# A change to a kernel

A Trainium2 kernel in Tile for eight cores. Each change is traced through the code before it is run; then its result is given, and at the end why.

## The inputs

From the reference program:

~~~python
kernel_name = 'mk_audio_tower_d1_tok_audfeat2048_r4_778e33'
~~~

The reference program's inputs, by name, type and shape, before any split over the cores:

~~~text
x: bfloat16 [64, 125, 64]
L0_tok_W: bfloat16 [1024, 512]
L0_tok_b: bfloat16 [512]
L0_tok_g1: bfloat16 [1024]
L0_tok_b1: bfloat16 [1024]
L0_tok_g2: bfloat16 [512]
L0_tok_b2: bfloat16 [512]
L0_attn_w_gate: bfloat16 [2816, 512]
L0_attn_g_gate: bfloat16 [512]
L0_attn_w_down: bfloat16 [512, 1408]
L0_attn_g_down: bfloat16 [1408]
L0_ffn_router_w: bfloat16 [32, 512]
L0_ffn_w_gate: bfloat16 [32, 512, 192]
L0_ffn_w_up: bfloat16 [32, 512, 192]
L0_ffn_w_down: bfloat16 [32, 192, 512]
~~~

## The kernel

This version passes the check below. Lines that stand in the diff are not repeated here, as marked.

~~~python
import concourse.bass as bass
from concourse import mybir
from concourse.kernels.custom_comms.mesh import (
    tile_mesh_allgather_device,
    tile_mesh_alltoall_device,
    tile_mesh_reducescatter_device,
)
G = [list(range(8))]
A = mybir.AluOpType
AF = mybir.ActivationFunctionType
X = mybir.AxisListType.X
BF = mybir.dt.bfloat16
F16 = mybir.dt.float16
F32 = mybir.dt.float32
E = mybir.EngineType
MAGIC = 12582912.0
OFF = 1536.0
ALL = ("core_a", "core_b", "hbm")
def input_shard_spec():
    return {
        "x": (ALL, None, None),
        "L0_attn_w_down": (ALL, None),
        "L0_attn_g_down": (ALL,),
        "L0_ffn_w_gate": (ALL, None, None),
        "L0_ffn_w_up": (ALL, None, None),
        "L0_ffn_w_down": (ALL, None, None),
    }
def kernel(tc, ins, outs):
    nc = tc.nc
    out = outs[0]
    pid = nc.sync.partition_id()
    T = 56
    with (
        tc.sbuf_pool(name="sb", bufs=1) as sb,
        tc.sbuf_pool(name="wk", bufs=2) as wk,
        tc.psum_pool(name="ps", bufs=2) as pp,
        tc.manual_schedule(engines={E.PE, E.Activation, E.DVE, E.SP}),
    ):
        def ps(shape, dt, tag):
            return pp.tile(shape, dt, name="ps" + tag, tag=tag)
        idf = sb.tile([128, 128], F32, name="idf")
        nc.gpsimd.memset(idf[:], 0.0)
        nc.gpsimd.affine_select(
# ... lines 44 to 64 stand in the diff
            for j in range(2):
                nc.sync.dma_start(
                    out=wg[:, h * 2 + j, :],
                    in_=wgs[bass.ds(pid * 176 + (h * 1408 + j * 88), 88), :],
                )
        mg = sb.tile([128, 4, 4, 192], BF, name="mg")
        mu = sb.tile([128, 4, 4, 192], BF, name="mu")
        md = sb.tile([128, 6, 512], BF, name="md")
        def load_expert(w, n, e, after=None):
            i = nc.sync.dma_start(out=w[:, e], in_=ins[n][e].rearrange("(p k) i -> p k i", k=4))
            if after is not None:
                wait_for(i, after)
        def wait_for(i, after):
            tc.add_manual_dep(i.ins, after.ins.name, mybir.DependencyInfo(mybir.DependencyClass.Sync, mybir.DependencyReason.DATA), reason="dma order")
# ... lines 79 to 91 stand in the diff
                                pattern=[[-4, 8]], channel_multiplier=1)
        nc.gpsimd.affine_select(out=own[:], in_=own[:], compare_op=A.is_ge, fill=0.0, base=3,
                                pattern=[[4, 8]], channel_multiplier=-1)
        lm = sb.tile([32, 8, 4], F32, name="lm")
# ... lines 96 to 103 stand in the diff
        nc.vector.memset(e6[:], 1e-6)
        e5 = sb.tile([128, 1], F32, name="e5")
        nc.vector.memset(e5[:], 1e-5)
        e11 = sb.tile([128, 1], F32, name="e11")
        nc.vector.memset(e11[:], 1e-11)
        poff = sb.tile([128, 1], F32, name="poff")
        nc.vector.memset(poff[:], OFF)
        moff = sb.tile([128, 1], F32, name="moff")
        nc.vector.memset(moff[:], -OFF)
        oneb = sb.tile([128, 1], BF, name="oneb")
        nc.vector.memset(oneb[:], 1.0)
        wnum = sb.tile([128, 2], F32, name="wnum")
        nc.vector.memset(wnum[:, 0:1], 1.0 / (2816 * 512))
        nc.vector.memset(wnum[:, 1:2], 1.0 / (512 * 1408))
        idh = sb.tile([128, 128], F16, name="idh")
        xq = sb.tile([128, 4 * T + 2], BF, name="xq")
# ... lines 120 to 131 stand in the diff
        nc.scalar.activation(out=m3[:, 0:1], in_=ms[:, 1:2], func=AF.Ln, bias=e6[0:T])
        nc.scalar.activation(out=m3[:, 0:1], in_=m3[:, 0:1], func=AF.Exp, scale=0.5)
        gbf = sb.tile([128, 2, 8], F32, name="gbf")
        nc.vector.tensor_copy(out=gbf[:], in_=gb1[:])
        hi = sb.tile([128, 8, 58], BF, name="hi")
        lo = sb.tile([128, 8, T], BF, name="lo")
        xg = sb.tile([128, 8, T], F32, name="xg")
        nc.vector.tensor_copy(out=hi[:, :, 56:58], in_=gb1[:].rearrange("p a k -> p k a"))
        for i in range(2):
            s4 = slice(4 * i, 4 * i + 4)
            nc.vector.tensor_tensor(out=xg[:, s4], in0=xps[:, s4], in1=gbf[:, 0, s4].unsqueeze(2).to_broadcast([128, 4, T]), op=A.mult)
            nc.vector.tensor_copy(out=hi[:, s4, 0:T], in_=xg[:, s4])
            nc.vector.tensor_tensor(out=lo[:, s4], in0=xg[:, s4], in1=hi[:, s4, 0:T], op=A.subtract)
        dg1 = sb.tile([T, 3, T], F32, name="dg1")
        nc.vector.tensor_scalar(out=m3[:, 1:2], in0=ms[:, 1:2], scalar1=1e-6, scalar2=1e-6, op0=A.add, op1=A.mult)
# ... lines 147 to 164 stand in the diff
                    nc.tensor.matmul(yp[:, k, :], w_, hi[:, kk, :], start=(kk == 0 and k == 0), stop=False)
                    nc.tensor.matmul(yp[:, k, 0:T], w_, lo[:, kk, :], start=False, stop=False)
                else:
                    nc.tensor.matmul(yp[:, k, 0:T], w_, lo[:, kk, :], start=False, stop=False)
                    nc.tensor.matmul(yp[:, k, :], w_, hi[:, kk, :], start=False, stop=(k == 3))
        def bc4(ap):
            return ap.unsqueeze(1).to_broadcast([128, 4, T])
        def bct(ap):
            return ap.unsqueeze(2).to_broadcast([128, 4, T])
        def mean4(src, tag):
            m_ = ps([128, T], F32, tag)
            for k in range(4):
                nc.tensor.matmul(m_[:], onm[:], src[:, k, :], start=(k == 0), stop=(k == 3))
# ... lines 178 to 215 stand in the diff
        q2 = sb.tile([128, 4, T], BF, name="q2")
        nc.scalar.activation(out=q2[:], in_=c2[:], func=AF.Square)
        c2b = sb.tile([128, 4, T], BF, name="c2b")
        nc.vector.tensor_copy(out=c2b[:], in_=c2[:])
        Ap = ps([128, T], F32, "D")
        for k in range(4):
            nc.tensor.matmul(Ap[:], G2[:, k, :], c2b[:, k, :], start=(k == 0), stop=(k == 3))
        vt2 = ps([T, 1], F32, "A")
# ... lines 224 to 238 stand in the diff
        nc.scalar.activation(out=r2[:], in_=r2[:], func=AF.Exp, scale=-0.5)
# ... lines 240 to 271 stand in the diff
        nc.gpsimd.tensor_tensor(out=h[:], in0=cg[:], in1=bc4(r2[:]), op=A.mult)
        nc.gpsimd.tensor_tensor(out=h[:], in0=h[:], in1=bct(b2f), op=A.add)
        mx = sb.tile([128, T], F32, name="mx")
        nc.vector.tensor_reduce(out=mx[:], in_=u3[:].rearrange("p k t -> p t k"), op=A.max, axis=X, apply_absolute_value=True)
        vv = sb.tile([T, 1], F32, name="vv")
        nc.vector.scalar_tensor_tensor(out=vv[:], in0=D2[:], scalar=r2t[:], in1=DBs[:], op0=A.mult, op1=A.add)
        nc.vector.scalar_tensor_tensor(out=vv[:], in0=vv[:], scalar=r2t[:], in1=B2[0:T], op0=A.mult, op1=A.add)
        nc.scalar.activation(out=vv[:], in_=vv[:], func=AF.Ln, scale=1.0 + 1e-6, bias=e11[0:T])
        sd3 = sb.tile([T, 1], F32, name="sd3")
        nc.scalar.activation(out=sd3[:], in_=vv[:], func=AF.Exp, scale=0.5)
        rr = sb.tile([T, 1], F32, name="rr")
        nc.scalar.activation(out=rr[:], in_=vv[:], func=AF.Exp, scale=-0.5)
        mt = ps([T, 128], F32, "C")
# ... lines 285 to 290 stand in the diff
        dg = sb.tile([T, T], F32, name="dg")
        nc.vector.tensor_scalar(out=dg[:], in0=idf[0:T, 0:T], scalar1=iv[:], scalar2=127.0, op0=A.mult, op1=A.mult)
        sc = ps([128, T], F32, "D")
        nc.tensor.matmul(sc[:], onf[0:T, :], dg[:], start=True, stop=True)
        al = sb.tile([T, 1], F32, name="al")
# ... lines 296 to 301 stand in the diff
        tile_mesh_allgather_device(tc, xqa[:], xq[:], "R p f -> S p R f", replica_groups=G)
        nc.scalar.preload_act_table_set("silu_and_others")
        rwt = sb.tile([128, 4, 32], BF, name="rwt")
        p_ = ps([128, 4, 32], BF, "C")
# ... lines 306 to 326 stand in the diff
            for a in range(4):
# ... lines 328 to 336 stand in the diff
        for j in range(11):
            nc.tensor.transpose(p_[:, j, :], dq[:, j * 128:(j + 1) * 128], idh[0:64, 0:64])
# ... lines 339 to 348 stand in the diff
        wdf = wda[:].rearrange("p j r o -> p j (r o)")
        alx = sb.tile([T, 2, 4, 8, 14], BF, name="alx")
        for i in range(2):
            (nc.vector, nc.gpsimd)[i].tensor_tensor(
                out=alx[:, i], in0=idb[0:T, 0:T].rearrange("p (t l) -> p t l", t=4).unsqueeze(2).to_broadcast([T, 4, 8, 14]),
                in1=xqa[0:T, :, 224 + i].unsqueeze(1).unsqueeze(3).to_broadcast([T, 4, 8, 14]), op=A.mult)
        alp = ps([112, 4], F32, "C")
# ... lines 356 to 361 stand in the diff
                nc.tensor.matmul(gp[:], xr[:, k, t].rearrange("p r l -> p (r l)"),
                                 wgt[:, k].rearrange("p a o -> p (a o)"), start=(k == 0), stop=(k == 3))
            if t == 0:
                for t_ in range(4):
                    for i in range(2):
# ... lines 367 to 382 stand in the diff
        sq2 = sb.tile([T, 1], F32, name="sq2")
        rs2 = sb.tile([T, 1], F32, name="rs2")
        nc.scalar.preload_act_table_set("natural_log_exp_and_others")
        ssr = nc.vector.tensor_reduce(out=ss2[:], in_=st[:, :, 1], op=A.add, axis=X)
        load_expert(mg, "L0_ffn_w_gate", 3, ssr)
        load_expert(mu, "L0_ffn_w_up", 3)
        nc.sync.dma_start(
            out=md[:], in_=ins["L0_ffn_w_down"].rearrange("e i h -> (e i) h").rearrange("(t p) h -> p t h", p=128)
        )
        nc.scalar.activation(out=ss2[:], in_=ss2[:], func=AF.Ln, scale=1.0 / 1408, bias=e6[0:T])
        nc.scalar.activation(out=sq2[:], in_=ss2[:], func=AF.Exp, scale=0.5)
        nc.vector.tensor_reduce(out=am2[:], in_=st[:, :, 0], op=A.max, axis=X)
        nc.vector.scalar_tensor_tensor(out=am2[:], in0=sq2[:], scalar=1e-5, in1=am2[:], op0=A.mult, op1=A.max)
        nc.scalar.activation(out=rs2[:], in_=ss2[:], func=AF.Exp, scale=-0.5)
        iv2 = sb.tile([T, 1], F32, name="iv2")
# ... lines 398 to 404 stand in the diff
        qt_ = ps([128, 11, T], F16, "A")
        for j in range(11):
            nc.tensor.transpose(qt_[:, j, :], uq[:, j * 128:(j + 1) * 128], idh[0:T, 0:T])
        qT = sb.tile([128, 11, T], BF, name="qT")
        nc.scalar.activation(out=qT[:, 0:5], in_=qt_[:, 0:5], func=AF.Identity, bias=moff[:])
        nc.vector.tensor_scalar(out=qT[:, 5:11], in0=qt_[:, 5:11], scalar1=OFF, scalar2=None, op0=A.subtract)
        bt = ps([128, T], F32, "C")
        nc.tensor.matmul(bt[:], onf[0:T, :], dg2[:], start=True, stop=True)
        bts = sb.tile([128, T], F32, name="bts")
        nc.scalar.copy(out=bts[:], in_=bt[:])
        mgs = sb.tile([128, 2, 4, 128], BF, name="mgs")
        mus = sb.tile([128, 2, 4, 128], BF, name="mus")
        for w, ws in ((mg, mgs), (mu, mus)):
            for i in range(2):
                nc.gpsimd.tensor_copy(out=ws[:, i, :, 0:64], in_=w[:, 2 * i, :, 128:192])
                nc.gpsimd.tensor_copy(out=ws[:, i, :, 64:128], in_=w[:, 2 * i + 1, :, 0:64])
        zp = ps([128, 4, T], F32, "B")
        for k in range(4):
            for j in range(11):
                nc.tensor.matmul(zp[:, k, :], wdf[:, j, k::4], qT[:, j, :], start=(j == 0), stop=(j == 10))
        zs = sb.tile([128, 4, T], F32, name="zs")
        nc.vector.tensor_tensor(out=zs[:], in0=zp[:], in1=bc4(bts[:]), op=A.mult)
        h2 = sb.tile([128, 4, T], BF, name="h2")
        nc.vector.tensor_tensor(out=h2[:], in0=zs[:], in1=h[:], op=A.add)
        m_ = mean4(h2, "C")
        c4 = sb.tile([128, 4, T], BF, name="c4")
        nc.vector.tensor_tensor(out=c4[:], in0=h2[:], in1=bc4(m_[:]), op=A.subtract)
        xa = sb.tile([128, 8, 4, T], BF, name="xa")
        tile_mesh_allgather_device(
            tc, xa[:].rearrange("p r k t -> p r (k t)"), c4[:].rearrange("p k t -> p (k t)"),
            "R p f -> S p R f", replica_groups=G)
        lg = ps([T, 32], F32, "C")
        for k in range(4):
            nc.tensor.matmul(lg[:], c4[:, k, :], rwt[:, k, :], start=(k == 0), stop=(k == 3))
        q4 = sb.tile([128, 4, T], BF, name="q4")
        nc.scalar.activation(out=q4[:], in_=c4[:], func=AF.Square)
        vt4 = ps([T, 1], F32, "D")
        for k in range(4):
            nc.tensor.matmul(vt4[:], q4[:, k, :], onm[:, 0:1], start=(k == 0), stop=(k == 3))
        ls_ = sb.tile([T, 32], F32, name="ls_")
        nc.vector.tensor_copy(out=ls_[:], in_=lg[:])
        m8 = sb.tile([T, 8], F32, name="m8")
        nc.vector.max(out=m8[:], in_=ls_[:])
        rp = sb.tile([T, 32], F32, name="rp")
        nc.vector.match_replace(out=rp[:], in_to_replace=m8[:], in_values=ls_[:], imm_value=-1e30)
        r4 = sb.tile([T, 1], F32, name="r4")
        nc.scalar.activation(out=r4[:], in_=vt4[:], func=AF.Ln, bias=e5[0:T])
        nc.scalar.activation(out=r4[:], in_=r4[:], func=AF.Exp, scale=-0.5)
        nm = sb.tile([T, 1], F32, name="nm")
        nc.vector.tensor_scalar(out=nm[:], in0=m8[:, 0:1], scalar1=r4[:], scalar2=-1.0, op0=A.mult, op1=A.mult)
        ex = sb.tile([T, 32], F32, name="ex")
        nc.scalar.activation(out=ex[:], in_=ls_[:], func=AF.Exp, scale=r4[:], bias=nm[:])
        nc.scalar.preload_act_table_set("silu_and_others")
        sm = sb.tile([T, 1], F32, name="sm")
        we = sb.tile([T, 32], F32, name="we")
        wb = sb.tile([T, 33], BF, name="wb")
        nc.vector.tensor_copy(out=wb[:, 32:33], in_=r4[:])
        nc.vector.scalar_tensor_tensor(out=we[:], in0=rp[:], scalar=-1e29, in1=ex[:], op0=A.is_lt, op1=A.mult, accum_out=sm[:])
        nc.vector.reciprocal(out=sm[:], in_=sm[:])
        nc.vector.tensor_scalar(out=wb[:, 0:32], in0=we[:], scalar1=sm[:], scalar2=r4[:], op0=A.mult, op1=A.mult)
        wtp = ps([33, T], BF, "D")
        nc.tensor.transpose(wtp[:], wb[:], idb[0:T, 0:T])
        wt = sb.tile([33, T], BF, name="wt")
        nc.vector.tensor_copy(out=wt[:], in_=wtp[:])
        wa = sb.tile([33, 8, T], BF, name="wa")
        tile_mesh_allgather_device(tc, wa[:], wt[:], "R p f -> S p R f", replica_groups=G)
        def ecols(w, ws, t, k):
            if t % 3 == 0:
                return w[:, 2 * (t // 3), k, 0:128]
            if t % 3 == 2:
                return w[:, 2 * (t // 3) + 1, k, 64:192]
            return ws[:, t // 3, k, :]
        PARTS = ((0, 40), (40, 16))
# ... lines 478 to 487 stand in the diff
                nc.tensor.matmul(up[:], ecols(mu, mus, t, k), xa[:, :, k, lo_:lo_ + n], start=(k == 0), stop=(k == 3))
            live[p, t] = (gp, up)
        def weights(t):
# ... lines 491 to 516 stand in the diff
            rpt[p] = sb.tile([128, 8, 4 * n], BF, name=f"rpt{p}")
            for k in range(4):
                dp = ps([128, 8 * n], F32, "D")
                for t in range(6):
                    nc.tensor.matmul(dp[:], md[:, t, k::4], hT[p][:, t, :], start=(t == 0), stop=(t == 5))
                dst = acc[p][:, :, k, :]
                src = dp[:].rearrange("p (r t) -> p r t", r=8)
                if k % 2:
                    nc.vector.tensor_copy(out=dst, in_=src)
                else:
                    nc.scalar.copy(out=dst, in_=src)
            tile_mesh_alltoall_device(tc, rpt[p][:], acc[p][:].rearrange("p r k t -> p r (k t)"), replica_groups=G)
        fa = {}
        for p, (lo_, n) in enumerate(PARTS):
            fp = ps([n, 512], F32, "AB"[p])
            for k in range(4):
                nc.tensor.matmul(fp[:, k::4], h2[:, k, lo_:lo_ + n], idb[:], start=(k == 0), stop=False)
            rs = sb.tile([128, 4 * n], BF, name=f"rs{p}")
            with nc.allow_low_precision("sum of eight in fp32, stored bf16"):
                nc.vector.tensor_reduce(out=rs[:], in_=rpt[p][:].rearrange("p r f -> p f r"), op=A.add, axis=X)
            for k in range(4):
                nc.tensor.matmul(fp[:, k::4], rs[:, k * n:(k + 1) * n], idb[:], start=False, stop=(k == 3))
            ft = sb.tile([n, 512], BF, name=f"ft{p}")
            nc.vector.tensor_copy(out=ft[:, 0:256], in_=fp[:, 0:256])
            nc.scalar.copy(out=ft[:, 256:512], in_=fp[:, 256:512])
            fa[p] = sb.tile([n, 8, 512], BF, name=f"fa{p}")
            tile_mesh_allgather_device(tc, fa[p][:], ft[:], "R p f -> S p R f", replica_groups=G)
            nc.sync.dma_start(
                out=out.rearrange("b s h -> (b s) h").rearrange("(r l) h -> l r h", r=8)[lo_:lo_ + n], in_=fa[p][:])
~~~

## The check

Each version is built for the chip and then run in the instruction-level simulator with its race detector on. The run must end, and the outputs must be finite and agree with the reference within bounds. A version can fail by a data race, a semaphore race, a deadlock, NaN or inf, wrong values, a read of memory that it has not written, or a refusal by the build. The simulator fills memory that was never written with NaN and refuses most reads of bytes that still belong to an earlier tile. Tile gives a tile its slot at its first write; tiles of one tag take their slots in the order in which the code first writes them, while other ready work may be reordered; a deadlock over slots is found when the kernel is built. The race detector takes semaphore waits and drains, with what follows from them, as order. Queue order serves between TensorE's matmuls and transposes, except in the row-tile case below; on another engine it does not order a compute instruction's write after an earlier compute instruction's read, whatever the distance. It also counts as data races, when nothing orders them, two engines on one PSUM bank and 32-partition quadrant, reads included; two matmuls from different row tiles of one tiling mode into one bank and quadrant; and two Pool instructions in which different Q7 cores both read or both write the same 16 partitions, the cores being counted from each operand's start partition. A wait on an engine's compute instruction covers its earlier compute instructions. Most reads of SBUF or PSUM bytes last written under another tensor's name are refused, padding included.

## Change 1, to the kernel above

~~~diff
--- before.py
+++ after.py
@@ -44,21 +44,31 @@
             out=idf[:], in_=idf[:], compare_op=A.not_equal, fill=1.0, base=0,
             pattern=[[-1, 128]], channel_multiplier=1,
         )
+        nc.scalar.preload_act_table_set("natural_log_exp_and_others")
+        onm = sb.tile([128, 128], BF, name="onm")
+        nc.vector.memset(onm[:], 1.0 / 512)
+        wz = sb.tile([128, 512], BF, name="wz")
+        nc.vector.memset(wz[:], 0.0)
+        def warm(n):
+            w_ = ps([128, 512], F32, "D")
+            for _ in range(n):
+                nc.tensor.matmul(w_[:], onm[:], wz[:], start=True, stop=True)
         xt = sb.tile([T, 1024], BF, name="xt")
         nc.sync.dma_start(
             out=xt[:, :],
             in_=ins["x"][:, 0:112, :].rearrange("b (q t) f -> b q (t f)", q=7),
         )
         gb1 = sb.tile([128, 2, 8], BF, name="gb1")
-        nc.scalar.dma_start(out=gb1[:, 0, :], in_=ins["L0_tok_g1"].rearrange("(p k) -> p k", k=8))
-        nc.scalar.dma_start(out=gb1[:, 1, :], in_=ins["L0_tok_b1"].rearrange("(p k) -> p k", k=8))
+        nc.sync.dma_start(out=gb1[:, 0, :], in_=ins["L0_tok_g1"].rearrange("(p k) -> p k", k=8))
         W = sb.tile([128, 8, 512], BF, name="W")
         Wv = ins["L0_tok_W"].rearrange("(p k) n -> p k n", k=8)
         for i in range(4):
-            (nc.scalar, nc.sync)[i % 2].dma_start(out=W[:, 2 * i:2 * i + 2], in_=Wv[:, 2 * i:2 * i + 2])
+            nc.sync.dma_start(out=W[:, 2 * i:2 * i + 2], in_=Wv[:, 2 * i:2 * i + 2])
+            if i == 0:
+                nc.sync.dma_start(out=gb1[:, 1, :], in_=ins["L0_tok_b1"].rearrange("(p k) -> p k", k=8))
         v2 = sb.tile([128, 4, 4], BF, name="v2")
         wd = sb.tile([64, 1408], BF, name="wd")
-        nc.scalar.dma_start(out=wd[:], in_=ins["L0_attn_w_down"][:, :])
+        nc.sync.dma_start(out=wd[:], in_=ins["L0_attn_w_down"][:, :])
         wg = sb.tile([88, 4, 512], BF, name="wg")
         wgs = ins["L0_attn_w_gate"]
         for h in range(2):
@@ -79,13 +89,18 @@
         for e in range(2):
             load_expert(mg, "L0_ffn_w_gate", e)
             load_expert(mu, "L0_ffn_w_up", e)
-        nc.scalar.preload_act_table_set("natural_log_exp_and_others")
         for i, nme in enumerate(("L0_tok_b", "L0_tok_g2", "L0_tok_b2", "L0_attn_g_gate")):
             nc.gpsimd.dma_start(out=v2[:, i, :], in_=ins[nme].rearrange("(p k) -> p k", k=4))
         rw = sb.tile([32, 512], BF, name="rw")
         nc.gpsimd.dma_start(out=rw[:], in_=ins["L0_ffn_router_w"][:, :])
         gdn = sb.tile([112, 176], BF, name="gdn")
         nc.gpsimd.dma_start(out=gdn[:], in_=ins["L0_attn_g_down"].rearrange("(a n) -> a n", a=1).to_broadcast([112, 176]))
+        v2f = sb.tile([128, 4, 4], F32, name="v2f")
+        nc.gpsimd.tensor_copy(out=v2f[:], in_=v2[:])
+        bb, g2f, b2f, ggf = (v2f[:, i, :] for i in range(4))
+        G2 = sb.tile([128, 4, 128], BF, name="G2")
+        nc.gpsimd.tensor_tensor(out=G2[:], in0=onm[:].unsqueeze(1).to_broadcast([128, 4, 128]),
+                                in1=g2f.unsqueeze(2).to_broadcast([128, 4, 128]), op=A.mult)
         own = sb.tile([32, 8], F32, name="own")
         nc.gpsimd.memset(own[:], 1.0)
         nc.gpsimd.affine_select(out=own[:], in_=own[:], compare_op=A.is_ge, fill=0.0, base=0,
@@ -96,8 +111,9 @@
         nc.gpsimd.memset(lm[:], 0.0)
         nc.gpsimd.affine_select(out=lm[:], in_=lm[:], compare_op=A.not_equal, fill=1.0, base=0,
                                 pattern=[[-4, 8], [-1, 4]], channel_multiplier=1)
-        onm = sb.tile([128, 128], BF, name="onm")
-        nc.vector.memset(onm[:], 1.0 / 512)
+        sel = sb.tile([33, 7, 128], BF, name="sel")
+        nc.gpsimd.memset(sel[:], 0.0)
+        nc.gpsimd.memset(sel[32:33, 6, :], 1.0)
         onf = sb.tile([128, 128], F32, name="onf")
         nc.vector.memset(onf[:], 1.0)
         e6 = sb.tile([128, 1], F32, name="e6")
@@ -120,12 +136,15 @@
         nc.vector.memset(xq[:, 224:226], 0.0)
         idb = sb.tile([128, 128], BF, name="idb")
         nc.vector.tensor_copy(out=idb[:], in_=idf[:])
+        nc.vector.tensor_copy(out=idh[:], in_=idf[:])
         bs = sb.tile([T, 2, 6], F32, name="bs")
         for i in range(2):
             nc.vector.bn_stats(out=bs[:, i, :], in_=xt[:, i * 512:(i + 1) * 512])
+        warm(5)
         xps = ps([128, 8, T], BF, "A")
         for k in range(8):
             nc.tensor.transpose(xps[:, k, :], xt[:, k::8], idb[0:T, 0:T])
+        warm(3)
         ms = sb.tile([T, 2], F32, name="ms")
         nc.vector.bn_aggr(out=ms[:], in_=bs[:].rearrange("p a b -> p (a b)"))
         m3 = sb.tile([T, 2], F32, name="m3")
@@ -147,18 +166,13 @@
         nc.vector.tensor_scalar(out=dg1[:, 0, :], in0=idf[0:T, 0:T], scalar1=ms[:, 0:1], scalar2=-1.0, op0=A.mult, op1=A.mult)
         nc.vector.tensor_scalar(out=dg1[:, 1, :], in0=idf[0:T, 0:T], scalar1=m3[:, 0:1], scalar2=None, op0=A.mult)
         nc.vector.tensor_scalar(out=dg1[:, 2, :], in0=idf[0:T, 0:T], scalar1=m3[:, 1:2], scalar2=None, op0=A.mult)
-        bp = ps([128, 3, T], F32, "C")
-        nc.tensor.matmul(bp[:], onf[0:T, :], dg1[:], start=True, stop=True)
-        bcs = sb.tile([128, 3, T], F32, name="bcs")
-        nc.scalar.copy(out=bcs[:], in_=bp[:])
-        v2f = sb.tile([128, 4, 4], F32, name="v2f")
-        nc.vector.tensor_copy(out=v2f[:], in_=v2[:])
-        bb, g2f, b2f, ggf = (v2f[:, i, :] for i in range(4))
-        G2 = sb.tile([128, 4, 128], BF, name="G2")
-        nc.gpsimd.tensor_tensor(out=G2[:], in0=onm[:].unsqueeze(1).to_broadcast([128, 4, 128]),
-                                in1=g2f.unsqueeze(2).to_broadcast([128, 4, 128]), op=A.mult)
         yp = ps([128, 4, 58], F32, "B")
         for kk in range(8):
+            if kk == 6:
+                bp = ps([128, 3, T], F32, "C")
+                nc.tensor.matmul(bp[:], onf[0:T, :], dg1[:], start=True, stop=True)
+                bcs = sb.tile([128, 3, T], F32, name="bcs")
+                nc.scalar.copy(out=bcs[:], in_=bp[:])
             for k in range(4):
                 w_ = W[:, kk, k::4]
                 if kk < 7:
@@ -178,38 +192,32 @@
             return m_
         bm = ps([128, 4], F32, "C")
         nc.tensor.matmul(bm[:], onf[:], b2f, start=True, stop=True)
-        ls = sb.tile([32, 4], F32, name="ls")
-        nc.vector.tensor_reduce(out=ls[:], in_=lm[:].rearrange("p c l -> p l c"), op=A.add, axis=X)
-        sel = sb.tile([33, 7, 128], BF, name="sel")
-        nc.vector.tensor_scalar(out=ls[:], in0=ls[:], scalar1=own[:, bass.ds(nc.vector.partition_id(), 1)], scalar2=None, op0=A.mult)
-        nc.gpsimd.memset(sel[:], 0.0)
-        nc.gpsimd.memset(sel[32:33, 6, :], 1.0)
-        nc.gpsimd.tensor_copy(out=sel[0:32, 0:6].rearrange("p a b -> p (a b)").rearrange("p (l i) -> p l i", l=4),
-                              in_=ls[:].unsqueeze(2).to_broadcast([32, 4, 192]))
         awd = sb.tile([64, 1408], BF, name="awd")
         nc.vector.tensor_scalar(out=awd[:].bitcast(mybir.dt.uint16), in0=wd[:].bitcast(mybir.dt.uint16), scalar1=0x7FFF, scalar2=None, op0=A.bitwise_and)
         cd = sb.tile([128, 4, 2], F32, name="cd")
         nc.vector.tensor_copy(out=cd[:], in_=yp[:, :, 56:58])
-        nc.vector.tensor_tensor(out=cd[:, :, 1], in0=cd[:, :, 1], in1=bb, op=A.add)
+        nc.gpsimd.tensor_tensor(out=cd[:, :, 1], in0=cd[:, :, 1], in1=bb, op=A.add)
+        pd = sb.tile([128, 4, T], F32, name="pd")
+        nc.gpsimd.tensor_tensor(out=pd[:], in0=bc4(bcs[:, 1, :]), in1=bct(cd[:, :, 1]), op=A.mult)
         y = sb.tile([128, 4, T], F32, name="y")
-        for k in range(4):
-            nc.vector.scalar_tensor_tensor(out=y[:, k, :], in0=bcs[:, 0, :], scalar=cd[:, k, 0:1], in1=yp[:, k, 0:T], op0=A.mult, op1=A.add)
-        for k in range(4):
-            nc.vector.scalar_tensor_tensor(out=y[:, k, :], in0=bcs[:, 1, :], scalar=cd[:, k, 1:2], in1=y[:, k, :], op0=A.mult, op1=A.add)
+        nc.vector.tensor_tensor(out=y[:], in0=bc4(bcs[:, 0, :]), in1=bct(cd[:, :, 0]), op=A.mult)
+        nc.vector.tensor_tensor(out=y[:], in0=yp[:, :, 0:T], in1=y[:], op=A.add)
+        nc.vector.tensor_tensor(out=y[:], in0=y[:], in1=pd[:], op=A.add)
         yb = sb.tile([128, 4, T], BF, name="yb")
         nc.vector.tensor_copy(out=yb[:], in_=y[:])
         awg = sb.tile([88, 4, 512], BF, name="awg")
-        nc.vector.tensor_scalar(out=awg[:].bitcast(mybir.dt.uint16), in0=wg[:].bitcast(mybir.dt.uint16), scalar1=0x7FFF, scalar2=None, op0=A.bitwise_and)
+        U16 = mybir.dt.uint16
+        nc.vector.tensor_scalar(out=awg[:, 0:2].bitcast(U16), in0=wg[:, 0:2].bitcast(U16), scalar1=0x7FFF, scalar2=None, op0=A.bitwise_and)
+        j4 = sb.tile([128, 4], F32, name="j4")
         bmean = sb.tile([128, 1], F32, name="bmean")
-        nc.vector.tensor_reduce(out=bmean[:], in_=bm[:], op=A.add, axis=X)
-        nc.vector.tensor_scalar(out=bmean[:], in0=bmean[:], scalar1=1.0 / 512, scalar2=None, op0=A.mult)
+        nc.scalar.activation(out=j4[:], in_=bm[:], func=AF.Identity, scale=1.0 / 512, accum_out=bmean[:])
         b2c = sb.tile([128, 2, 4], F32, name="b2c")
-        nc.vector.tensor_scalar(out=b2c[:, 0, :], in0=b2f, scalar1=bmean[:], scalar2=None, op0=A.subtract)
-        nc.vector.tensor_tensor(out=b2c[:, 1, :], in0=b2c[:, 0, :], in1=b2c[:, 0, :], op=A.mult)
+        nc.gpsimd.tensor_scalar(out=b2c[:, 0, :], in0=b2f, scalar1=bmean[:], scalar2=None, op0=A.subtract)
+        nc.gpsimd.tensor_tensor(out=b2c[:, 1, :], in0=b2c[:, 0, :], in1=b2c[:, 0, :], op=A.mult)
         bgg = sb.tile([128, 4], F32, name="bgg")
-        nc.vector.tensor_tensor(out=bgg[:], in0=b2c[:, 0, :], in1=ggf, op=A.mult)
+        nc.gpsimd.tensor_tensor(out=bgg[:], in0=b2c[:, 0, :], in1=ggf, op=A.mult)
         b2s = sb.tile([128, 4], F32, name="b2s")
-        nc.vector.tensor_scalar(out=b2s[:], in0=b2c[:, 0, :], scalar1=2.0 / 512, scalar2=None, op0=A.mult)
+        nc.gpsimd.tensor_scalar(out=b2s[:], in0=b2c[:, 0, :], scalar1=2.0 / 512, scalar2=0.0, op0=A.mult, op1=A.add)
         m_ = mean4(yb, "C")
         c2 = sb.tile([128, 4, T], F32, name="c2")
         nc.vector.tensor_tensor(out=c2[:], in0=y[:], in1=bc4(m_[:]), op=A.subtract)
@@ -224,15 +232,16 @@
         v_ = mean4(q2, "C")
         for k in range(4):
             nc.tensor.matmul(vt2[:], q2[:, k, :], onm[:, 0:1], start=(k == 0), stop=(k == 3))
+        B2p = ps([128, 4], F32, "C")
+        nc.tensor.matmul(B2p[:], onf[:], b2c[:, 1, :], start=True, stop=True)
         pt = ps([128, 2], F32, "D")
         for j in range(11):
             nc.tensor.matmul(pt[:, 1:2], awd[:, j * 128:(j + 1) * 128], oneb[0:64, :], start=(j == 0), stop=(j == 10))
         for j in range(16):
             nc.tensor.matmul(pt[:, 0:1], awg[:, j // 4, (j % 4) * 128:(j % 4 + 1) * 128], oneb[0:88, :], start=(j == 0), stop=(j == 15))
-        B2p = ps([128, 4], F32, "C")
-        nc.tensor.matmul(B2p[:], onf[:], b2c[:, 1, :], start=True, stop=True)
         cg = sb.tile([128, 4, T], F32, name="cg")
         nc.vector.tensor_tensor(out=cg[:], in0=c2[:], in1=bct(g2f), op=A.mult)
+        nc.vector.tensor_scalar(out=awg[:, 2:4].bitcast(U16), in0=wg[:, 2:4].bitcast(U16), scalar1=0x7FFF, scalar2=None, op0=A.bitwise_and)
         r2 = sb.tile([128, T], F32, name="r2")
         nc.vector.tensor_tensor(out=r2[:], in0=v_[:], in1=bcs[:, 2, :], op=A.add)
         nc.scalar.activation(out=r2[:], in_=r2[:], func=AF.Ln)
@@ -240,32 +249,31 @@
         d3 = sb.tile([128, 4, T], F32, name="d3")
         nc.vector.tensor_tensor(out=d3[:], in0=cg[:], in1=bc4(Ap[:]), op=A.subtract)
         B2 = sb.tile([128, 1], F32, name="B2")
-        nc.vector.tensor_reduce(out=B2[:], in_=B2p[:], op=A.add, axis=X)
-        nc.vector.tensor_scalar(out=B2[:], in0=B2[:], scalar1=1.0 / 512, scalar2=None, op0=A.mult)
+        nc.scalar.activation(out=j4[:], in_=B2p[:], func=AF.Identity, scale=1.0 / 512, accum_out=B2[:])
         r2t = sb.tile([T, 1], F32, name="r2t")
         nc.vector.tensor_tensor(out=r2t[:], in0=vt2[:], in1=m3[:, 1:2], op=A.add)
         u3 = sb.tile([128, 4, T], F32, name="u3")
         nc.vector.tensor_tensor(out=u3[:], in0=d3[:], in1=bct(ggf), op=A.mult)
         nc.scalar.activation(out=r2t[:], in_=r2t[:], func=AF.Ln)
         nc.scalar.activation(out=r2t[:], in_=r2t[:], func=AF.Exp, scale=-0.5)
+        q3 = sb.tile([128, 4, T], BF, name="q3")
+        nc.scalar.activation(out=q3[:], in_=d3[:], func=AF.Square)
+        DB = ps([T, 1], F32, "A")
+        for k in range(4):
+            nc.tensor.matmul(DB[:], d3[:, k, :], b2s[:, k:k + 1], start=(k == 0), stop=(k == 3))
         part = sb.tile([128, 2], F32, name="part")
         nc.scalar.copy(out=part[:], in_=pt[:])
-        q3 = sb.tile([128, 4, T], BF, name="q3")
-        nc.scalar.activation(out=q3[:], in_=d3[:], func=AF.Square)
+        DBs = sb.tile([T, 1], F32, name="DBs")
+        nc.scalar.copy(out=DBs[:], in_=DB[:])
         pt2 = ps([128, 2], F32, "A")
         nc.tensor.matmul(pt2[:], onf[:], part[:], start=True, stop=True)
         pts = sb.tile([128, 2], F32, name="pts")
         nc.scalar.copy(out=pts[:], in_=pt2[:])
         pta = sb.tile([128, 8, 2], F32, name="pta")
         tile_mesh_allgather_device(tc, pta[:], pts[:], "R p f -> S p R f", replica_groups=G)
-        DB = ps([T, 1], F32, "A")
-        for k in range(4):
-            nc.tensor.matmul(DB[:], d3[:, k, :], b2s[:, k:k + 1], start=(k == 0), stop=(k == 3))
         D2 = ps([T, 1], F32, "D")
         for k in range(4):
             nc.tensor.matmul(D2[:], q3[:, k, :], onm[:, 0:1], start=(k == 0), stop=(k == 3))
-        DBs = sb.tile([T, 1], F32, name="DBs")
-        nc.scalar.copy(out=DBs[:], in_=DB[:])
         nc.vector.tensor_tensor(out=u3[:], in0=u3[:], in1=bc4(r2[:]), op=A.mult)
         nc.vector.tensor_tensor(out=u3[:], in0=u3[:], in1=bct(bgg[:]), op=A.add)
         h = sb.tile([128, 4, T], F32, name="h")
@@ -285,6 +293,14 @@
         nc.tensor.transpose(mt[:], mx[:], idf[:])
         am = sb.tile([T, 1], F32, name="am")
         nc.vector.tensor_reduce(out=am[:], in_=mt[:], op=A.max, axis=X)
+        sw = sb.tile([128, 2], F32, name="sw")
+        siv = sb.tile([128, 2], F32, name="siv")
+        swr = nc.vector.tensor_reduce(out=sw[:], in_=pta[:].rearrange("p r f -> p f r"), op=A.add, axis=X)
+        load_expert(mg, "L0_ffn_w_gate", 2, swr)
+        load_expert(mu, "L0_ffn_w_up", 2)
+        nc.vector.tensor_tensor(out=sw[:], in0=sw[:], in1=wnum[:], op=A.mult)
+        nc.vector.tensor_scalar(out=sw[:], in0=sw[:], scalar1=1e-5, scalar2=None, op0=A.max)
+        nc.vector.reciprocal(out=siv[:], in_=sw[:])
         nc.vector.scalar_tensor_tensor(out=am[:], in0=sd3[:], scalar=1e-5, in1=am[:], op0=A.mult, op1=A.max)
         iv = sb.tile([T, 1], F32, name="iv")
         nc.vector.reciprocal(out=iv[:], in_=am[:])
@@ -296,6 +312,9 @@
         nc.vector.tensor_scalar(out=al[:], in0=am[:], scalar1=rr[:], scalar2=1.0 / 127.0, op0=A.mult, op1=A.mult)
         nc.vector.tensor_copy(out=xq[0:T, 224:225], in_=al[:])
         nc.vector.tensor_tensor(out=xq[0:T, 225:226], in0=al[:], in1=xq[0:T, 224:225], op=A.subtract)
+        wq = sb.tile([88, 4, 512], F16, name="wq")
+        wqf = wq[:].rearrange("p a d -> p (a d)")
+        nc.vector.tensor_scalar(out=wq[:, 0:2], in0=wg[:, 0:2], scalar1=siv[0:88, 0:1], scalar2=OFF, op0=A.mult, op1=A.add)
         nc.vector.tensor_tensor(out=u3[:], in0=u3[:], in1=bc4(sc[:]), op=A.mult)
         nc.vector.tensor_scalar(out=xq[:, 0:224], in0=u3[:].rearrange("p k t -> p (k t)"), scalar1=MAGIC, scalar2=MAGIC, op0=A.add, op1=A.subtract)
         xqa = sb.tile([128, 8, 4 * T + 2], BF, name="xqa")
@@ -306,21 +325,10 @@
         for k in range(4):
             nc.tensor.transpose(p_[:, k, :], rw[:, k::4], idb[0:32, 0:32])
         nc.scalar.copy(out=rwt[:], in_=p_[:])
-        sw = sb.tile([128, 2], F32, name="sw")
-        siv = sb.tile([128, 2], F32, name="siv")
-        nc.vector.tensor_copy(out=idh[:], in_=idf[:])
-        swr = nc.vector.tensor_reduce(out=sw[:], in_=pta[:].rearrange("p r f -> p f r"), op=A.add, axis=X)
-        load_expert(mg, "L0_ffn_w_gate", 2, swr)
-        load_expert(mu, "L0_ffn_w_up", 2)
-        nc.vector.tensor_tensor(out=sw[:], in0=sw[:], in1=wnum[:], op=A.mult)
-        nc.vector.tensor_scalar(out=sw[:], in0=sw[:], scalar1=1e-5, scalar2=None, op0=A.max)
-        nc.vector.reciprocal(out=siv[:], in_=sw[:])
-        wq = sb.tile([88, 4, 512], F16, name="wq")
-        wqf = wq[:].rearrange("p a d -> p (a d)")
-        nc.vector.tensor_scalar(out=wqf, in0=wg[:].rearrange("p a d -> p (a d)"), scalar1=siv[0:88, 0:1], scalar2=OFF, op0=A.mult, op1=A.add)
-        nc.vector.tensor_scalar(out=wqf, in0=wqf, scalar1=OFF + 1, scalar2=OFF - 1, op0=A.min, op1=A.max)
+        nc.scalar.activation(out=wq[:, 2:4], in_=wg[:, 2:4], func=AF.Identity, scale=siv[0:88, 0:1], bias=poff[0:88])
+        for a in range(2):
+            nc.vector.tensor_scalar(out=wq[:, 2 * a:2 * a + 2], in0=wq[:, 2 * a:2 * a + 2], scalar1=OFF + 1, scalar2=OFF - 1, op0=A.min, op1=A.max)
         dq = sb.tile([64, 1408], F16, name="dq")
-        nc.scalar.activation(out=dq[:], in_=wd[:], func=AF.Identity, scale=siv[0:64, 1:2], bias=poff[0:64])
         wgt = sb.tile([128, 4, 4, 88], BF, name="wgt")
         for k in range(4):
             p_ = ps([128, 4, 88], F16, "D")
@@ -328,9 +336,11 @@
                 nc.tensor.transpose(p_[:, a, :], wq[:, a, k::4], idh[0:88, 0:88])
             if k % 2 == 0:
                 nc.vector.tensor_scalar(out=wgt[:, k], in0=p_[:], scalar1=OFF, scalar2=None, op0=A.subtract)
-                if k == 0:
+                if k == 2:
                     nc.vector.tensor_scalar(out=dq[:], in0=dq[:], scalar1=OFF + 1, scalar2=OFF - 1, op0=A.min, op1=A.max)
             else:
+                if k == 1:
+                    nc.scalar.activation(out=dq[:], in_=wd[:], func=AF.Identity, scale=siv[0:64, 1:2], bias=poff[0:64])
                 nc.scalar.activation(out=wgt[:, k], in_=p_[:], func=AF.Identity, bias=moff[:])
         wdt = sb.tile([128, 11, 64], BF, name="wdt")
         p_ = ps([128, 11, 64], F16, "D")
@@ -339,10 +349,7 @@
         xr = sb.tile([128, 4, 4, 8, 14], BF, name="xr")
         for k in range(4):
             src = xqa[:, :, k * T:(k + 1) * T].rearrange("p r (t l) -> p t r l", t=4)
-            if k == 3:
-                nc.scalar.copy(out=xr[:, k], in_=src)
-            else:
-                nc.vector.tensor_copy(out=xr[:, k], in_=src)
+            nc.vector.tensor_copy(out=xr[:, k], in_=src)
         nc.scalar.activation(out=wdt[:], in_=p_[:], func=AF.Identity, bias=moff[:])
         wda = sb.tile([128, 11, 8, 64], BF, name="wda")
         tile_mesh_allgather_device(tc, wda[:], wdt[:], "R p j o -> S p j R o", replica_groups=G)
@@ -356,6 +363,10 @@
         als = sb.tile([112, 4], F32, name="als")
         pay = sb.tile([112, 4, 178], BF, name="pay")
         sf = sb.tile([112, 4], F32, name="sf")
+        us = []
+        def square(t):
+            j_ = wk.tile([112, 176], BF, name="j_")
+            nc.scalar.activation(out=j_[:], in_=us[t][:], func=AF.Square, accum_out=sf[:, t:t + 1])
         for t in range(4):
             gp = ps([112, 352], F32, "AB"[t % 2])
             for k in range(4):
@@ -367,16 +378,23 @@
                         nc.tensor.matmul(alp[:, t_:t_ + 1], alx[:, i, t_].rearrange("p r l -> p (r l)"), oneb[0:T, :], start=(i == 0), stop=(i == 1))
                 nc.vector.tensor_scalar(out=als[:], in0=alp[:], scalar1=sw[0:112, 0:1], scalar2=None, op0=A.mult)
             s_ = wk.tile([112, 176], BF, name="s_")
-            u_ = wk.tile([112, 176], BF, name="u_")
-            j_ = wk.tile([112, 176], BF, name="j_")
+            u_ = sb.tile([112, 176], BF, name=f"u_{t}")
             nc.scalar.activation(out=s_[:], in_=gp[:, 0:176], func=AF.Silu, scale=als[:, t:t + 1])
             nc.vector.scalar_tensor_tensor(out=u_[:], in0=gp[:, 176:352], scalar=als[:, t:t + 1], in1=s_[:], op0=A.mult, op1=A.mult)
             nc.vector.tensor_tensor(out=pay[:, t, 0:176], in0=u_[:], in1=gdn[:], op=A.mult)
-            nc.scalar.activation(out=j_[:], in_=u_[:], func=AF.Square, accum_out=sf[:, t:t + 1])
+            us.append(u_)
+            if t:
+                square(t - 1)
             nc.vector.tensor_reduce(out=pay[:, t, 176:177], in_=pay[:, t, 0:176], op=A.max, axis=X, apply_absolute_value=True)
+        square(3)
         nc.vector.tensor_copy(out=pay[:, :, 177], in_=sf[:])
         ua = sb.tile([T, 8, 178], BF, name="ua")
         tile_mesh_alltoall_device(tc, ua[:], pay[:], "R (S p) t f -> S (t p) R f", replica_groups=G)
+        ls = sb.tile([32, 4], F32, name="ls")
+        nc.vector.tensor_reduce(out=ls[:], in_=lm[:].rearrange("p c l -> p l c"), op=A.add, axis=X)
+        nc.vector.tensor_scalar(out=ls[:], in0=ls[:], scalar1=own[:, bass.ds(nc.vector.partition_id(), 1)], scalar2=None, op0=A.mult)
+        nc.vector.tensor_copy(out=sel[0:32, 0:6].rearrange("p a b -> p (a b)").rearrange("p (l i) -> p l i", l=4),
+                              in_=ls[:].unsqueeze(2).to_broadcast([32, 4, 192]))
         st = ua[:, :, 176:178]
         am2 = sb.tile([T, 1], F32, name="am2")
         ss2 = sb.tile([T, 1], F32, name="ss2")
@@ -398,7 +416,8 @@
         nc.vector.reciprocal(out=iv2[:], in_=am2[:])
         nc.vector.tensor_scalar(out=iv2[:], in0=iv2[:], scalar1=127.0, scalar2=None, op0=A.mult)
         uq = sb.tile([T, 1408], F16, name="uq")
-        nc.vector.tensor_scalar(out=uq[:].rearrange("p (r f) -> p r f", r=8), in0=ua[:, :, 0:176], scalar1=iv2[:], scalar2=OFF, op0=A.mult, op1=A.add)
+        for i in range(2):
+            nc.vector.tensor_scalar(out=uq[:, i * 704:(i + 1) * 704].rearrange("p (r f) -> p r f", r=4), in0=ua[:, 4 * i:4 * i + 4, 0:176], scalar1=iv2[:], scalar2=OFF, op0=A.mult, op1=A.add)
         nc.vector.tensor_scalar(out=am2[:], in0=am2[:], scalar1=rs2[:], scalar2=1.0 / 127.0, op0=A.mult, op1=A.mult)
         dg2 = sb.tile([T, T], F32, name="dg2")
         nc.vector.tensor_scalar(out=dg2[:], in0=idf[0:T, 0:T], scalar1=am2[:], scalar2=sw[0:T, 1:2], op0=A.mult, op1=A.mult)
@@ -478,10 +497,10 @@
         wr = sb.tile([128, 7, 8, T], BF, name="wr")
         hT = [sb.tile([128, 6, 8 * n], BF, name=f"hT{i}") for i, (lo_, n) in enumerate(PARTS)]
         live = {}
-        def gate_up(p, t):
+        def gate_up(p, t, tg):
             lo_, n = PARTS[p]
-            gp = ps([128, 8 * n], F32, "A")
-            up = ps([128, 8 * n], F32, "B")
+            gp = ps([128, 8 * n], F32, tg[0])
+            up = ps([128, 8 * n], F32, tg[1])
             for k in range(4):
                 nc.tensor.matmul(gp[:], ecols(mg, mgs, t, k), xa[:, :, k, lo_:lo_ + n], start=(k == 0), stop=(k == 3))
             for k in range(4):
@@ -491,26 +510,37 @@
             wp = ps([128, 448], F32, "C")
             nc.tensor.matmul(wp[:], sel[:, t], wa[:].rearrange("p r t -> p (r t)"), start=True, stop=True)
             nc.scalar.copy(out=wr[:, t].rearrange("p r t -> p (r t)"), in_=wp[:])
-        def glu(p, t):
-            gp, up = live.pop((p, t))
+        v3 = lambda a: a.rearrange("p (r t) -> p r t", r=8)
+        sil = {}
+        def glu1(p, t):
             lo_, n = PARTS[p]
-            v3 = lambda a: a.rearrange("p (r t) -> p r t", r=8)
             s_ = wk.tile([128, 8 * n], BF, name=f"ms{p}")
+            nc.vector.tensor_tensor(out=v3(s_[:]), in0=v3(live[p, t][0][:]), in1=wr[:, 6, :, lo_:lo_ + n], op=A.mult)
+            nc.scalar.activation(out=s_[:], in_=s_[:], func=AF.Silu)
+            sil[p, t] = s_
+        def glu2(p, t):
+            lo_, n = PARTS[p]
             v_ = wk.tile([128, 8 * n], BF, name=f"mv{p}")
-            nc.vector.tensor_tensor(out=v3(s_[:]), in0=v3(gp[:]), in1=wr[:, 6, :, lo_:lo_ + n], op=A.mult)
-            nc.scalar.activation(out=s_[:], in_=s_[:], func=AF.Silu)
-            nc.vector.tensor_tensor(out=v3(v_[:]), in0=v3(s_[:]), in1=wr[:, t, :, lo_:lo_ + n], op=A.mult)
-            nc.vector.tensor_tensor(out=hT[p][:, t, :], in0=up[:], in1=v_[:], op=A.mult)
+            nc.vector.tensor_tensor(out=v3(v_[:]), in0=v3(sil.pop((p, t))[:]), in1=wr[:, t, :, lo_:lo_ + n], op=A.mult)
+            nc.vector.tensor_tensor(out=hT[p][:, t, :], in0=live.pop((p, t))[1][:], in1=v_[:], op=A.mult)
         order = [(p, t) for p in range(2) for t in range(6)]
+        tags = [("A", "B"), ("A", "B"), ("D", "D")] + [("A", "B")] * 9
         for i, (p, t) in enumerate(order):
-            gate_up(p, t)
-            if i == 1:
+            gate_up(p, t, tags[i])
+            if i < 2:
+                continue
+            if i == 2:
                 weights(6)
-            if 1 <= i <= 6:
-                weights(i - 1)
-            if i:
-                glu(*order[i - 1])
-        glu(1, 5)
+                weights(0)
+                glu1(*order[0])
+                weights(1)
+                glu1(*order[1])
+                glu2(*order[0])
+            if 2 <= i <= 5:
+                weights(i)
+            glu1(*order[i])
+            glu2(*order[i - 1])
+        glu2(1, 5)
         acc, rpt = {}, {}
         for p, (lo_, n) in enumerate(PARTS):
             acc[p] = sb.tile([128, 8, 4, n], BF, name=f"acc{p}")
~~~

### Trace

1. Hunks in order.
- Setup: the ACT table preload and `onm` move up; `wz` (128x512 bf16) and `warm(n)` (tag D) are new. The `gb1`, `W` and `wd` loads move to SP.
- Constants: `v2f` goes to Pool, and `v2f` and `G2` come earlier. The `sel` memsets go early. `idh` goes early. `warm(5)` and `warm(3)` surround the `xps` transposes.
- `bp`/`bcs` move inside the `kk` loop at 6.
- `cd`, `pd`, `b2c`, `bgg` and `b2s` go to Pool; `y` becomes three DVE ops; `bmean` and `B2` go to ACT through `j4`; `awg` is split.
- `B2p` precedes `pt`; `DB` precedes `pt2`.
- `sw`, `siv` and `swr` precede `iv`; `wq` is split DVE/ACT; the `dq` write moves to k==1 and its clamp to k==2; `xr` is all DVE.
- `u_` gets four names; `square` lags by one; `ls` and the `sel` fill go to DVE after the alltoall; `uq` is split.
- The expert loop gains `tags` with ("D","D"), `glu1` and `glu2`.

2. `warm`. `onm` and `wz` are written by DVE memsets before use. The output is 512 fp32 = 2048 B, one bank. Tag D starts with two `w_` tiles, then `Ap`, `pt`, `D2`, `sc`. A `w_` is never read, so its release depends only on its matmuls. All later users first write from PE in order, and `Ap` is written whole by its matmuls. The local `w_` does not clash with the loop's `w_ = W[:, kk, k::4]`.

3. Early Pool work. `v2f` reads `v2` after its four DMAs; `G2` reads `onm` (DVE) and `v2f`, all from partition 0. Names `bb, g2f, b2f, ggf` are bound before `bm` and `cd` use them. The pair `memset(sel[:])` and `memset(sel[32:33, 6, :])` deserves care: with cores counted from the start partition, partition 32 is written by core 2 and then core 0. Does anything order them? They overlap in bytes of one tile, and Tile tracks write-after-write and emits the semaphores. The overlap gives Tile the edge to place a semaphore wait between such instructions. The move puts no new writer between them.

4. `bp` at kk==6. PE has issued six `kk` trips into `yp` (tag B) and then writes `bp` (tag C), a different bank, so the open accumulation keeps its written bits. `bp` needs `dg1`, whose DVE work needs only `ms`, `m3` and `idf`. `lo` and `hi` come before it on DVE and need only `xps`. ACT's `bcs` copy follows the `m3` activations. No cycle.

5. The `y` chain. `cd` is copied from PSUM by DVE; Pool then touches only SBUF: `cd[:, :, 1]`, `bb`, `bcs`, `pd`. The PSUM page forbids GpSimd a PSUM operand, and none appears. DVE reads `cd[:, :, 0]` while Pool writes `cd[:, :, 1]`: different elements. `y = bcs0*cd0`, plus `yp`, plus `pd = bcs1*cd1` equals the old sum. Only one input, `yp`, is in PSUM. `y` in place covers identical addresses.

6. `bmean` and `B2`. ACT Identity with scale 1/512 and `accum_out` sums four columns: sum/512, as before. The activation page says identity-like functions are filler in every set, so ln/exp being active does not harm it. `j4` is written twice by ACT, a dependency Tile sees. On Pool, `b2c`, `bgg` and `b2s` have SBUF operands and a [128,1] fp32 scalar. `b2s` carries `scalar2=0.0, op1=A.add`, which changes nothing. Whether Pool's `tensor_scalar` takes `scalar2=None` for `b2c` is not settled by a printed line; nothing shown forbids it. This stays a small build risk.

7. Tags C and A. C: `bp`, `bm`, `m_`, `v_`, `B2p`, `mt`. `m_` waits on the `bcs` copy; `v_` waits on the `bm` activation, which ACT has before `q2`; `B2p` waits on DVE's `c2`; `mt` waits on `r2`. A: `xps`, `vt2`, `DB`, `pt2`. `DB` waits on `xg`; `pt2` waits on `r2t`'s add. PE order is `v_`, `vt2`, `B2p`, `pt`, `DB`, `pt2`, `D2`. `pt` needs all of `awg`; its second half sits on DVE after `cg` and waits on nothing from PE after `c2`'s mean. `DB` needs `d3` (`Ap`, already issued) and `b2s`. ACT runs `r2`, `B2`, `r2t`, `q3`, `part`, `DBs`, `pts`, each producer issued earlier. No cycle.

8. `sw` before `iv`. DVE now blocks on `pta` before `xq` is made. `pta` needs each core's `pts`, which depends on PE, ACT, Pool and earlier DVE work, not on `xq`. On SP the loads waiting on `swr` now precede the `xqa` exchange; `swr` still depends only on `pta`. The collective bodies are left out, but this ordering has no backward edge across cores.

9. `wq` and `dq`. DVE writes `wq[:, 0:2]`, ACT writes `wq[:, 2:4]` with scale `siv` and bias `poff[0:88]`, then DVE clamps both halves. Both stores round to fp16 near 1536, where spacing is 1, as the old `dq` did. Is `dq` clamped before it is written? ACT writes at k==1 and DVE clamps at k==2, after in program order. The transposes use `idh`, now written earlier. The D tiles rotate, each evacuated by DVE or ACT.

10. Gate loop. t=0: Silu and `u_0`, no square. t=1: Silu, `u_1`, square(0). t=3: square(2), and `square(3)` follows. `sf` therefore has four columns before `pay[:, :, 177]`. `s_` at t=2 needs `s_0` released by `u_0`, earlier on DVE. `u_` has its own storage, +704 B net; the other growth is small and the total cannot be formed.

11. `sel` fill and `uq`. `lm` and `own` are Pool-written. 6*128 = 768 = 4*192. DVE fills only `sel[0:32, 0:6]` after the memsets, and `weights` reads later. `uq` halves cover 0:704 and 704:1408 from ranks 0:4 and 4:8.

12. Expert loop. i=0 and 1 take both A and both B slots. i=2 takes D twice: `gp` waits for `vt4` (read by `r4`), `up` for `wtp` (copied to `wt`), both earlier. Then weights 6 and 0, glu1(0), weights 1, glu1(1), glu2(0), weights 2, glu1(2), glu2(1). Does i=3 find A and B free? Their holder was order 0, read by glu1(0) and glu2(0), both issued. i=5 needs order 3, whose glu2 ran at i=4. The `ms0` third tile in glu1(2) needs `sil` 0 released, which glu2(0) did earlier on DVE; at i=11 the same lag holds and `glu2(1, 5)` closes. `wr[:, t]` is written for t=0,1 at i=2 and t=2..5 at i=2..5, before glu2(t) at i=t+1. `dp` needs D slots freed by glu1(2) and glu2(2). 320 fp32 = 1280 B fits a bank.

13. Weighing. No certain fault appears. The riskiest access is the double D allocation at i=2, closed by the earlier reads of `vt4` and `wtp` and by `glu2(*order[1])` before the next trips. The residual risks are the Pool scalar form and unprinted totals. A pass is forecast.

Verdict before the run: it passes the check (chance of passing: 83 in 100).

### Result

The version read memory that it had not written, or went out of bounds.

~~~text
concourse.bass_interp.WorkerFailure: Worker process crashed during simulation: 1 (exit code 1), 2 (exit code 1), 3 (exit code 1), 4 (exit code 1), 5 (exit code 1), 6 (exit code 1), 7 (exit code 1), 8 (exit code 1)
Worker 1 raised RuntimeError: Attempt to read data for sbuf tensor awg_317 (id: 50) accessed memory that's uninitialized
(The other workers' errors are in this exception's `raised`, and on stderr.)
~~~

## Trying a fix

Worker 1's error names `awg_317` (id 50; both numbers are labels) and bytes never written; the other workers' errors are not shown. The change splits the old whole write of `awg`. `awg[:, 0:2]` is still written before `mean4(yb, "C")`, but `awg[:, 2:4]` is written after `cg`, below the 16 matmuls into `pt[:, 0:1]`. These read `awg[:, j // 4]`, so j = 8 to 15 read planes 2 and 3. Tile derives dependencies from code order: the later write becomes one that waits for those reads, not their producer. A repair can put that write above the j loop. Placing `cg` and the write there together keeps the split and the exact DVE order. The moved writes of `wq`, `dq`, `sel` and `wr` precede their readers.

~~~diff
--- before.py
+++ after.py
@@ -238,9 +238,9 @@
         for j in range(11):
             nc.tensor.matmul(pt[:, 1:2], awd[:, j * 128:(j + 1) * 128], oneb[0:64, :], start=(j == 0), stop=(j == 10))
-        for j in range(16):
-            nc.tensor.matmul(pt[:, 0:1], awg[:, j // 4, (j % 4) * 128:(j % 4 + 1) * 128], oneb[0:88, :], start=(j == 0), stop=(j == 15))
         cg = sb.tile([128, 4, T], F32, name="cg")
         nc.vector.tensor_tensor(out=cg[:], in0=c2[:], in1=bct(g2f), op=A.mult)
         nc.vector.tensor_scalar(out=awg[:, 2:4].bitcast(U16), in0=wg[:, 2:4].bitcast(U16), scalar1=0x7FFF, scalar2=None, op0=A.bitwise_and)
+        for j in range(16):
+            nc.tensor.matmul(pt[:, 0:1], awg[:, j // 4, (j % 4) * 128:(j % 4 + 1) * 128], oneb[0:88, :], start=(j == 0), stop=(j == 15))
         r2 = sb.tile([128, T], F32, name="r2")
         nc.vector.tensor_tensor(out=r2[:], in0=v_[:], in1=bcs[:, 2, :], op=A.add)
~~~

All four planes of `awg` are now written before the 16 matmuls in code order, so PE waits for DVE. `cg` and the write need only `c2`, `g2f` and `wg`, none from `pt`, so no cycle arises. Tiles, sizes and tag order stay as they were. The failing version had already built, which clears space and slots. What remains is a fault later in the long change that this early read hid. Chance of passing: 88 in 100.

The patched version passed the check.

The run confirms that `awg[:, 2:4]` was the only fault that the check found; no chip ran the patched version. The patch cures it: the j = 8 to 15 matmuls now have a producer to wait for. The split of `awg` stays, the order within DVE and within PE is unchanged, and nothing of the change is given up. The other hunks passed together, none alone.

## Why change 1 failed

The deciding rule comes from Tile's tracking of each tile's accesses: a read takes as producers only the writes traced before it. A write traced later can only wait for that read. Before the change, one `tensor_scalar` over all of `awg` stood above the loop and protected all 16 matmuls.

A chip would be harmed (not run): the matmuls would sum whatever SBUF held, corrupting `pt[:, 0:1]` and hence the gate scale in `sw`.

The trace in hindsight. Step 7 went wrong. It says "`pt` needs all of `awg`; its second half sits on DVE after `cg` and waits on nothing from PE after `c2`'s mean". That asks only whether DVE could reach the write, and assumes that the matmuls would wait for a write standing below them in the code. Step 1's hunk list, with "`awg` is split", never sets the write's place against the reader's. Step 13's "No certain fault appears" carries the miss into the forecast.

The diff shows it: the added `awg[:, 2:4]` line follows the `pt[:, 0:1]` loop, and 8 // 4 = 2. As traced, that DVE write does have to wait on PE, for the j = 8 to 15 reads, so the quoted clause is false as well.

Step 9 asked the right question of `dq`, "clamped before it is written?", and the same question of `awg` settles the case. In step 12, t = 0 and 1 of `wr` are written at i = 2 before `glu2`, which holds; the patched version leaves that loop unchanged and passed. Three details in the trace are wrong without bearing on the fault. Step 4 says that `hi` and `lo` need only `xps`; they also need `gb1`. Step 12 puts `glu2(t)` at i = t + 1, but for t = 0 it runs at i = 2, still after its `wr` write. Step 13 lets `glu2(*order[1])` close the double D allocation, but that call reads a B tile; the D tiles of order 2 are read by `glu1(*order[2])` at i = 2 and `glu2(*order[2])` at i = 3, before `dp` takes their slots.

To carry over. When one full write of a tile is split and a piece is moved, compare the place of each piece in the code with the first read of its index range; under Tile a read waits only for writes traced before it.
